# Shared-expert stage schedule around the routed slots: three groups before, one after, with explicit stage lists for each engine

A Trainium2 kernel in raw Bass, reviewed for correctness before it was run.

## The reference

~~~python
import numpy as np
import jax
import jax.numpy as jnp
def _softmax(x, axis=-1):
    return jax.nn.softmax(x, axis=axis)
def _gelu(x):
    return jax.nn.gelu(x, approximate=True)
def _silu(x):
    return jax.nn.silu(x)
def _sigmoid(x):
    return jax.nn.sigmoid(x)
def _layernorm(x, axis=-1, eps=1e-05):
    m = jnp.mean(x, axis=axis, keepdims=True)
    v = jnp.var(x, axis=axis, keepdims=True)
    return (x - m) / jnp.sqrt(v + eps)
def _scatter_add(tgt, idx, src, axis=0):
    return tgt.at[idx].add(src)
def _segment_sum(src, seg, n):
    return jax.ops.segment_sum(src, seg, n)
kernel_name = 'mk_seq_preln_d1_jaxref_r4_95ad8f'
def setup_inputs(seed: int=0):
    np.random.seed(seed)
    _w = jnp.asarray
    def _L0_attn_setup():
        import jax, jax.numpy as jnp
        import numpy as np
        B, T, D = (4, 512, 512)
        H = 8
        DK = D // H
        DV = D // H
        KCONV = 4
        L2_EPS = 1e-06
        RMS_EPS = 1e-05
        def short_conv_silu(x, w):
            t = x.shape[1]
            xp = jnp.pad(x, ((0, 0), (KCONV - 1, 0), (0, 0)))
            y = sum((xp[:, i:i + t, :] * w[:, i] for i in range(KCONV)))
            return jax.nn.silu(y)
        def l2norm(x):
            return x * jax.lax.rsqrt(jnp.sum(x * x, axis=-1, keepdims=True) + L2_EPS)
        def delta_rule(q, k, v, beta):
            q = q * q.shape[-1] ** (-0.5)
            qt = jnp.swapaxes(q, 0, 1)
            kt = jnp.swapaxes(k, 0, 1)
            vt = jnp.swapaxes(v, 0, 1)
            bt = jnp.swapaxes(beta, 0, 1)
            def step(S, inp):
                q_, k_, v_, b_ = inp
                u = b_[..., None] * (v_ - jnp.einsum('bhk,bhkv->bhv', k_, S))
                S = S + jnp.einsum('bhk,bhv->bhkv', k_, u)
                o = jnp.einsum('bhk,bhkv->bhv', q_, S)
                return (S, o)
            S0 = jnp.zeros((q.shape[0], q.shape[2], q.shape[3], v.shape[3]), q.dtype)
            _, o = jax.lax.scan(step, S0, (qt, kt, vt, bt))
            return jnp.swapaxes(o, 0, 1)
        key = jax.random.key(seed)
        ks = jax.random.split(key, 10)
        w = 0.02
        return {'hidden_states': jax.random.normal(ks[0], (B, T, D), jnp.float32), 'Wq': jax.random.normal(ks[1], (D, D), jnp.float32) * w, 'Wk': jax.random.normal(ks[2], (D, D), jnp.float32) * w, 'Wv': jax.random.normal(ks[3], (D, D), jnp.float32) * w, 'Wb': jax.random.normal(ks[4], (D, H), jnp.float32) * w, 'conv_q': jax.random.normal(ks[5], (D, KCONV), jnp.float32) * 0.3, 'conv_k': jax.random.normal(ks[6], (D, KCONV), jnp.float32) * 0.3, 'conv_v': jax.random.normal(ks[7], (D, KCONV), jnp.float32) * 0.3, 'norm_w': jnp.ones((DV,), jnp.float32), 'Wo': jax.random.normal(ks[8], (D, D), jnp.float32) * w}
    _L0_attn_in = _L0_attn_setup()
    def _L0_ffn_setup():
        import jax, jax.numpy as jnp
        import numpy as np
        H = 512
        I = 352
        E = 16
        G = 4
        TOPK_GROUP = 2
        K = 4
        SI = 2 * I
        SCALE = 1.0
        NORM = True
        B, S = (4, 128)
        def _swiglu(h):
            g, u = jnp.split(h, 2, axis=-1)
            return jax.nn.silu(g) * u
        def _combine_weights(xt, gate_w):
            T = xt.shape[0]
            scores = jax.nn.softmax(xt @ gate_w.T, axis=-1)
            group_scores = scores.reshape(T, G, E // G).max(axis=-1)
            _, gidx = jax.lax.top_k(group_scores, TOPK_GROUP)
            gmask = jnp.zeros((T, G), bool).at[jnp.arange(T)[:, None], gidx].set(True)
            emask = jnp.repeat(gmask, E // G, axis=1)
            masked = jnp.where(emask, scores, 0.0)
            w, eidx = jax.lax.top_k(masked, K)
            if NORM:
                w = w / (w.sum(-1, keepdims=True) + 1e-20)
            w = w * SCALE
            return jnp.zeros((T, E), xt.dtype).at[jnp.arange(T)[:, None], eidx].add(w)
        key = jax.random.key(seed)
        ks = jax.random.split(key, 6)
        sc = lambda fan_in: 1.0 / np.sqrt(fan_in)
        return {'x': jax.random.normal(ks[0], (B, S, H), jnp.float32), 'gate_w': jax.random.normal(ks[1], (E, H), jnp.float32) * sc(H), 'expert_up_w': jax.random.normal(ks[2], (E, 2 * I, H), jnp.float32) * sc(H), 'expert_down_w': jax.random.normal(ks[3], (E, H, I), jnp.float32) * sc(I), 'shared_up_w': jax.random.normal(ks[4], (2 * SI, H), jnp.float32) * sc(H), 'shared_down_w': jax.random.normal(ks[5], (H, SI), jnp.float32) * sc(SI)}
    _L0_ffn_in = _L0_ffn_setup()
    _d = {'L0_attn_hidden_states': _L0_attn_in['hidden_states'], 'L0_attn_Wq': _L0_attn_in['Wq'], 'L0_attn_Wk': _L0_attn_in['Wk'], 'L0_attn_Wv': _L0_attn_in['Wv'], 'L0_attn_Wb': _L0_attn_in['Wb'], 'L0_attn_conv_q': _L0_attn_in['conv_q'], 'L0_attn_conv_k': _L0_attn_in['conv_k'], 'L0_attn_conv_v': _L0_attn_in['conv_v'], 'L0_attn_norm_w': _L0_attn_in['norm_w'], 'L0_attn_Wo': _L0_attn_in['Wo'], 'L0_ffn_gate_w': _L0_ffn_in['gate_w'], 'L0_ffn_expert_up_w': _L0_ffn_in['expert_up_w'], 'L0_ffn_expert_down_w': _L0_ffn_in['expert_down_w'], 'L0_ffn_shared_up_w': _L0_ffn_in['shared_up_w'], 'L0_ffn_shared_down_w': _L0_ffn_in['shared_down_w']}
    _x0 = _d['L0_attn_hidden_states']
    _d['L0_attn_hidden_states'] = jax.random.normal(jax.random.fold_in(jax.random.key(seed), 1), (1, 2048, 512), dtype=_x0.dtype)
    del _x0
    return _d
def reference(L0_attn_hidden_states, L0_attn_Wq, L0_attn_Wk, L0_attn_Wv, L0_attn_Wb, L0_attn_conv_q, L0_attn_conv_k, L0_attn_conv_v, L0_attn_norm_w, L0_attn_Wo, L0_ffn_gate_w, L0_ffn_expert_up_w, L0_ffn_expert_down_w, L0_ffn_shared_up_w, L0_ffn_shared_down_w):
    def _L0_attn_ref(hidden_states, Wq, Wk, Wv, Wb, conv_q, conv_k, conv_v, norm_w, Wo):
        import jax, jax.numpy as jnp
        import numpy as np
        B, T, D = (4, 512, 512)
        H = 8
        DK = D // H
        DV = D // H
        KCONV = 4
        L2_EPS = 1e-06
        RMS_EPS = 1e-05
        def short_conv_silu(x, w):
            t = x.shape[1]
            xp = jnp.pad(x, ((0, 0), (KCONV - 1, 0), (0, 0)))
            y = sum((xp[:, i:i + t, :] * w[:, i] for i in range(KCONV)))
            return jax.nn.silu(y)
        def l2norm(x):
            return x * jax.lax.rsqrt(jnp.sum(x * x, axis=-1, keepdims=True) + L2_EPS)
        def delta_rule(q, k, v, beta):
            q = q * q.shape[-1] ** (-0.5)
            qt = jnp.swapaxes(q, 0, 1)
            kt = jnp.swapaxes(k, 0, 1)
            vt = jnp.swapaxes(v, 0, 1)
            bt = jnp.swapaxes(beta, 0, 1)
            def step(S, inp):
                q_, k_, v_, b_ = inp
                u = b_[..., None] * (v_ - jnp.einsum('bhk,bhkv->bhv', k_, S))
                S = S + jnp.einsum('bhk,bhv->bhkv', k_, u)
                o = jnp.einsum('bhk,bhkv->bhv', q_, S)
                return (S, o)
            S0 = jnp.zeros((q.shape[0], q.shape[2], q.shape[3], v.shape[3]), q.dtype)
            _, o = jax.lax.scan(step, S0, (qt, kt, vt, bt))
            return jnp.swapaxes(o, 0, 1)
        x = hidden_states
        q = short_conv_silu(x @ Wq, conv_q)
        k = short_conv_silu(x @ Wk, conv_k)
        v = short_conv_silu(x @ Wv, conv_v)
        b, t = (x.shape[0], x.shape[1])
        q = q.reshape(b, t, H, DK)
        k = k.reshape(b, t, H, DK)
        v = v.reshape(b, t, H, DV)
        q = l2norm(q)
        k = l2norm(k)
        beta = jax.nn.sigmoid(x @ Wb)
        o = delta_rule(q, k, v, beta)
        o = o * jax.lax.rsqrt(jnp.mean(o * o, axis=-1, keepdims=True) + RMS_EPS) * norm_w
        o = o.reshape(b, t, H * DV)
        return o @ Wo
    def _L0_ffn_ref(x, gate_w, expert_up_w, expert_down_w, shared_up_w, shared_down_w):
        import jax, jax.numpy as jnp
        import numpy as np
        H = 512
        I = 352
        E = 16
        G = 4
        TOPK_GROUP = 2
        K = 4
        SI = 2 * I
        SCALE = 1.0
        NORM = True
        B, S = (4, 128)
        def _swiglu(h):
            g, u = jnp.split(h, 2, axis=-1)
            return jax.nn.silu(g) * u
        def _combine_weights(xt, gate_w):
            T = xt.shape[0]
            scores = jax.nn.softmax(xt @ gate_w.T, axis=-1)
            group_scores = scores.reshape(T, G, E // G).max(axis=-1)
            _, gidx = jax.lax.top_k(group_scores, TOPK_GROUP)
            gmask = jnp.zeros((T, G), bool).at[jnp.arange(T)[:, None], gidx].set(True)
            emask = jnp.repeat(gmask, E // G, axis=1)
            masked = jnp.where(emask, scores, 0.0)
            w, eidx = jax.lax.top_k(masked, K)
            if NORM:
                w = w / (w.sum(-1, keepdims=True) + 1e-20)
            w = w * SCALE
            return jnp.zeros((T, E), xt.dtype).at[jnp.arange(T)[:, None], eidx].add(w)
        Bq, Sq, _ = x.shape
        xt = x.reshape(-1, H)
        cw = _combine_weights(xt, gate_w)
        out = jnp.zeros_like(xt)
        for e in range(E):
            a = _swiglu(xt @ expert_up_w[e].T)
            out = out + cw[:, e:e + 1] * (a @ expert_down_w[e].T)
        out = out + _swiglu(xt @ shared_up_w.T) @ shared_down_w.T
        return out.reshape(Bq, Sq, H)
    x = L0_attn_hidden_states
    x = x + _L0_attn_ref(_layernorm(x, axis=-1), L0_attn_Wq, L0_attn_Wk, L0_attn_Wv, L0_attn_Wb, L0_attn_conv_q, L0_attn_conv_k, L0_attn_conv_v, L0_attn_norm_w, L0_attn_Wo)
    x = x + _L0_ffn_ref(_layernorm(x, axis=-1), L0_ffn_gate_w, L0_ffn_expert_up_w, L0_ffn_expert_down_w, L0_ffn_shared_up_w, L0_ffn_shared_down_w)
    return x
_drawn_inputs = setup_inputs
def setup_inputs(seed=0):
    import zlib
    import numpy as np
    out = dict(_drawn_inputs(seed))
    spreads = {'L0_attn_norm_w': (1.0, 0.2)}
    factors = {}
    for name, (base, spread) in spreads.items():
        noise = np.random.default_rng([zlib.crc32(name.encode()), seed]).standard_normal(out[name].shape)
        drawn = base * np.exp(spread * noise) if base else spread * noise
        out[name] = jnp.asarray(drawn.astype(out[name].dtype))
    for name, factor in factors.items():
        out[name] = (out[name] * factor).astype(out[name].dtype)
    return out
~~~

## The kernel before

This version passed the check below.

Parts that the change does not touch are left out, as marked.

~~~python
from contextlib import ExitStack
import concourse.bass as bass
from concourse import mybir
F32 = mybir.dt.float32
I32 = mybir.dt.int32
ALU = mybir.AluOpType
ACT = mybir.ActivationFunctionType
AX = mybir.AxisListType
P = 128
T, D = 2048, 512
H, DH = 8, 64
NT = T // P
DC = D // P
HH = H // 2
TAPS = 4
HALO = TAPS - 1
LEVELS = 6
E = 16
LN_EPS, L2_EPS, RMS_EPS = 1e-5, 1e-6, 1e-5
I = 352
IC = [P, P, I - 2 * P]
UPW = DC * 2 * I
DNW = len(IC) * D
B = 32
BLOCKS = P // B
T_STARTS = 4
T_SIGNALS = {1: 2, 2: 2, 3: 2, 4: 2, 5: 3, 6: 1}
T_UPDATES = 2 * sum(T_SIGNALS.values())
Y_SIGNALS = {1: 1, 2: 1, 3: 1, 4: 1, 5: 2, 6: 1}
Y_COPIES = 2 * sum(Y_SIGNALS.values())
# ... lines 31 to 43 left out
class Chain:
# ... lines 45 to 54 left out
    def wait(self, k=None):
        k = self.k if k is None else k
        if k or self.started:
            self.eng.wait_ge(self.sem, self.tile.v * self.n + k)
def load_expert(eng, buf, up, down, loaded):
    eng.dma_start(buf[:, 0:UPW].rearrange("p (c n) -> p c n", c=DC),
                  up.rearrange("(c p) n -> p c n", p=P)).then_inc(loaded, 16)
    eng.dma_start(buf[:, UPW:UPW + 2 * D].rearrange("p (c n) -> p c n", c=2),
                  down[0:2 * P, :].rearrange("(c p) n -> p c n", p=P)).then_inc(loaded, 16)
    eng.dma_start(buf[0:IC[2], UPW + 2 * D:UPW + DNW], down[2 * P:I, :]).then_inc(loaded, 16)
def run_tiles(eng, step):
    a, b = (lambda v: Tile(v, 0)), (lambda v: Tile(v, 1))
# ... lines 67 to 78 left out
def attention(nc, es, x_d, wq_d, wk_d, wv_d, wb_d, cq_d, ck_d, cv_d, nw_d, wo_d, gw_d, wup_d, wdn_d, xall, lg, acc_d, xs_d,
              wsh1, s_wsh1):
    def sb(name, shape, dt=F32):
        return es.enter_context(nc.sbuf_tensor(name, shape, dt))
    def sem(name):
        return es.enter_context(nc.semaphore(name))
# ... lines 85 to 116 left out
    QT, KT, KBT = ([sb(f"{n}{i}", [P, DC, P]) for i in range(2)] for n in ("QT", "KT", "KBT"))
# ... lines 118 to 124 left out
    S = sb("S", [P, HH * DH])
    R, U = sb("R", [P, 2, HH, DH]), sb("U", [P, 2, HH, DH])
# ... lines 127 to 136 left out
    def bank(name):
        return es.enter_context(nc.psum_tensor(name, [P, D], F32))
# ... lines 139 to 186 left out
    with nc.Block() as block:
# ... lines 188 to 286 left out
        def _(act):
            cf = Chain(act, c_aF, 3)
            def xT_copy(t):
                wait_tile(act, s_xTp, t)
                wait_before(act, s_bp, t)
                act.activation(xnT[:, :, :], mats(pF[0][:, :]), ACT.Copy).then_inc(s_xnT, 1)
            def raw_copy(t, i):
                if i == 0:
# ... lines 295 to 303 left out
                wait_tile(act, s_proj, t, 3, i + 1)
                act.activation(raw[:, sec, HALO:], mats(pF[(i + 1) % 2][:, :]), ACT.Copy).then_inc(s_raw, 1)
            def silu(t, i):
                sec = slice(DC * i, DC * i + DC)
                wait_tile(act, s_conv, t, 3 * 4, 4 * i + 4)
                act.activation(sil[:, sec, :], acc[:, sec, :], ACT.Silu).then_inc(s_sil, 1)
            def tanh(t):
                wait_tile(act, s_bp, t)
                wait_before(act, s_beta, t)
                act.activation(th[:, :], pF[0][:, 0:H], ACT.Tanh, scale=0.5).then_inc(s_th, 1)
            def tok_copy(t, i):
                wait_tile(act, s_tokp, t, 3, i + 1)
                wait_before(act, s_knorm, t, 3)
                act.activation(tok[:, i, :], pF[(1, 0)[i]][:, :], ACT.Copy).then_inc(s_tok, 1)
                wait_before(act, s_ss, t, 2)
                act.activation(sq[:, i, :], pF[(1, 0)[i]][:, :], ACT.Square).then_inc(s_sq, 1)
            def back_copy(t, i):
# ... lines 321 to 323 left out
                act.activation(dst[:, :, :], mats(pF[i % 2][:, :]), ACT.Copy,
                               scale=DH ** -0.5 if i == 0 else 1.0).then_inc(s_qkT, 1)
            def ab_copy(t, hf):
                wait_tile(act, s_D1, t, 2, hf + 1)
                wait_before(act, s_Z, t, 2 * LEVELS)
                wait_before(act, s_T0, t, T_STARTS)
                for b in range(BLOCKS):
                    rows = slice(B * b, B * b + B)
                    act.activation(AB[hf][rows, :, rows], mats(pZ[hf][rows, :])[:, :, rows], ACT.Copy).then_inc(s_AB, 1)
            def a56_copy(t, hf):
                wait_before(act, s_Z, t, 2 * LEVELS)
                for b in (0, 2):
                    rows, cols = slice(B * b, B * b + B), slice(B * b + B, B * b + 2 * B)
                    act.activation(A5[hf][rows, :, cols], mats(pZ[hf][rows, :])[:, :, cols], ACT.Copy).then_inc(s_AT, 1)
                act.activation(A6[hf][:, :, :], mats(pZ[hf][0:DH, :])[:, :, DH:P], ACT.Copy).then_inc(s_AT, 1)
            def y_copy(t, k, hf):
                wait_tile(act, s_Y, t, 2 * LEVELS, 2 * k - 1 + hf)
# ... lines 341 to 344 left out
                if k < 5:
                    act.activation(Yst[hf][:, :, :], stack(pY[hf][:, :]), ACT.Copy).then_inc(s_Ys, 1)
                elif k == 5:
                    for b in (1, 3):
                        rows, cols = slice(B * b, B * b + B), slice(B * (b - 1), B * b)
                        act.activation(Y5[hf][rows, :, cols], stack(pY[hf][rows, :]), ACT.Copy).then_inc(s_Ys, 1)
                else:
                    act.activation(Y6[hf][DH:P, :, :], mats(pY[hf][DH:P, :])[:, :, 0:DH], ACT.Copy)\
# ... lines 353 to 358 left out
            def o_copy(t):
                wait_tile(act, s_Op, t)
                wait_before(act, s_oTp, t)
                for hf in range(2):
                    o = heads(pZ[hf][:, 0:HH * DH])
                    act.activation(by_half(osb, hf), o, ACT.Copy).then_inc(s_O, 1)
                    act.activation(by_half(osq, hf), o, ACT.Square).then_inc(s_O, 1)
            def oT_copy(t):
                wait_tile(act, s_oTp, t)
                wait_before(act, s_yp, t)
                act.activation(oT[:, :, :], mats(pF[1][:, :]), ACT.Copy).then_inc(s_oT, 1)
            def x2T_copy(t):
                wait_tile(act, s_x2Tp, t)
                wait_before(act, s_lgp, t)
                wait_before(act, s_hu, t)
                act.activation(x2g[:, :, :], mats(pF[0][:, :]), ACT.Copy).then_inc(s_x2nT, 1)
            def keep_x2n(t):
                wait_tile(act, s_x2n, t)
                act.activation(xall[:, t.v, :], x2n[:, :], ACT.Copy).then_inc(s_xkeep, 1)
            def shared_silu(t):
                wait_tile(act, s_hg, t)
                wait_before(act, s_ha, t)
                act.activation(ssg[:, :, :], mats(pZ[0][:, 0:len(IC) * P]), ACT.Silu).then_inc(s_hs, 1)
            def step(t, nxt, prev, old):
                if t:
# ... lines 384 to 425 left out
        def _(pe):
# ... lines 427 to 454 left out
            def to_tokens(t, i):
                wait_tile(pe, s_sil, t, 3, i + 1)
                if i == 0:
                    wait_tile(pe, s_raw, t, 3, 3)
                elif i == 1:
                    wait_tile(pe, s_th, t)
                else:
                    wait_tile(pe, s_sq, t, 2, 1)
                for c in range(DC):
                    mm = pe.transpose(pF[(1, 0, 1)[i]][:, c * P:(c + 1) * P], sil[:, DC * i + c, :], ident[:, :])
                mm.then_inc(s_tokp, 1)
            def to_channels(t, i):
                src = (qn, kn[t.par], nkb)[i]
                wait_tile(pe, s_knorm, t, 3, i + 1)
                if i == 0:
                    wait_tile(pe, s_sq, t, 2, 2)
                elif i == 1:
                    wait_tile(pe, s_vb, t)
                else:
                    wait_tile(pe, s_qkT, t, 3, 1)
                for c in range(DC):
# ... lines 476 to 494 left out
            def level_y(t, k, hf):
                if k == 1:
                    wait_tile(pe, s_T0, t, T_STARTS, 2 * hf + 2)
                else:
                    wait_tile(pe, s_Ys, t, Y_COPIES, through(Y_SIGNALS, k - 1, hf))
                    wait_tile(pe, s_T, t, T_UPDATES, through(T_SIGNALS, k - 1, hf, 1))
# ... lines 501 to 505 left out
                for n in range(HH):
                    if k < LEVELS:
                        mm = pe.matmul(in_turn(pY[hf][:, n * P:(n + 1) * P]), (AB if k < 5 else A5)[hf][:, n, :],
                                       repeated(Tst[hf][:, n, :]), start=True, stop=True)
                    else:
                        mm = pe.matmul(pY[hf][DH:P, n * P:n * P + DH], A6[hf][:, n, :], T64[hf][:, n, :],
                                       start=True, stop=True)
                mm.then_inc(s_Y, 1)
            def level_z(t, k, hf):
                wait_tile(pe, s_Ys, t, Y_COPIES, through(Y_SIGNALS, k, hf))
                if k == 1:
                    wait_tile(pe, s_PT, t, 2, hf + 1)
                else:
                    wait_tile(pe, s_T, t, T_UPDATES, through(T_SIGNALS, k - 1, hf))
                if k == LEVELS:
                    settle(pe)
                for n in range(HH):
                    if k < 5:
                        mm = pe.matmul(in_turn(pZT[hf][:, n * P:(n + 1) * P]), TiT[hf][:, n, :], repeated(Yst[hf][:, n, :]),
                                       start=True, stop=True)
                    elif k == 5:
                        pe.matmul(in_turn(pZT[hf][:, n * P:n * P + 2 * B]), TiT[hf][:, n, :],
                                  repeated(Y5[hf][:, n, 0:B], 2), start=True, stop=True)
                        mm = pe.matmul(in_turn(pZT[hf][:, n * P + 2 * B:(n + 1) * P]),
                                       Y5[hf][:, n, :],
                                       TiT[hf][:, n, :].rearrange("p (g o m) -> p g o m", g=2, o=2)[:, :, 1],
                                       start=True, stop=True)
                    else:
                        mm = pe.matmul(pZT[hf][0:DH, n * P + DH:(n + 1) * P], Y6[hf][DH:P, n, :],
                                       TiT[hf][DH:P, n, DH:P], start=True, stop=True)
                mm.then_inc(s_Z, 1)
            def state_out(t):
                wait_tile(pe, s_Ys, t, Y_COPIES)
                if isinstance(t.v, int) and t.v == 0:
                    pe.wait_ge(s_S0, 1)
                else:
                    wait_before(pe, s_S, t)
                for hf in range(2):
# ... lines 544 to 608 left out
            def shared_up(t, part):
                if isinstance(t.v, int) and t.v == 0:
                    pe.wait_ge(s_wsh, 3 * 16)
                for c in range(len(IC)):
                    for k in range(DC):
                        lo = 2 * I * k + I * part + P * c
# ... lines 615 to 617 left out
            def shared_gate(t, cur, prev):
                wait_tile(pe, s_x2nT, t)
                if cur:
                    wait_tile(pe, s_AT, cur, 2 * 3, 3)
                elif prev:
                    wait_tile(pe, s_O, prev, 4)
                shared_up(t, 0)
# ... lines 625 to 629 left out
            def shared_down(t, newer):
                wait_tile(pe, s_ha, t)
                if newer:
                    wait_tile(pe, s_x2nT, newer)
                for c in range(len(IC)):
                    mm = pe.matmul(pF[0][:, :], sa[0:IC[c], c, :], wsh[0:IC[c], UPW + D * c:UPW + D * (c + 1)],
                                   start=(c == 0), stop=(c == len(IC) - 1))
                mm.then_inc(s_hd, 1)
            pe.wait_ge(s_const, 5)
# ... lines 639 to 707 left out
        def _(dve):
# ... lines 709 to 739 left out
            def ln1_stats(t):
                fr.begin(t)
                if isinstance(t.v, int) and t.v < 2:
                    dve.wait_ge(s_xload, 16 if t.v == 0 else 4 * 16)
                fr.wait(0)
                wait_before(dve, s_xn, t)
# ... lines 746 to 758 left out
            def conv(t, i, half):
# ... lines 760 to 767 left out
                for j in range(TAPS - 1):
                    for c in cs:
# ... lines 770 to 773 left out
                        if j < TAPS - 2:
                            last[c] = fr.done(ins)
                        else:
                            ins.then_inc(s_conv, 1)
            def betas(t):
# ... lines 779 to 817 left out
            def update_t(t, k, hf):
                wait_tile(dve, s_Z, t, 2 * LEVELS, 2 * k - 1 + hf)
                if k == 1:
                    wait_tile(dve, s_T0, t, T_STARTS, 2 * hf + 2)
                else:
                    wait_tile(dve, s_T, t, T_UPDATES, through(T_SIGNALS, k - 1, hf))
                if k < 5:
# ... lines 825 to 830 left out
                    dve.copy_predicated(blocks(TiT[hf][:, :, :]),
                                        blocks(m_up[:, k:k + 1, :]).to_broadcast([P, HH, BLOCKS, B]),
                                        over_blocks(ZTs[hf][:, :, :])).then_inc(s_T, 1)
                elif k == 5:
                    wait_tile(dve, s_T64, t, 2 * 2, 2 * (hf + 1))
                    dve.tensor_copy(T64[hf][B:2 * B, :, 0:B], stack(pZT[hf][B:2 * B, :])).then_inc(s_T, 1)
                    for g in range(2):
                        rows = slice(DH * g, DH * g + B)
                        dve.tensor_copy(TiT[hf][rows, :, DH * g + B:DH * g + 2 * B],
                                        mats(pZT[hf][rows, :])[:, :, (2 + g) * B:(3 + g) * B])\
                           .then_inc(s_T, 1)
                else:
                    dve.tensor_copy(TiT[hf][0:DH, :, DH:P], mats(pZT[hf][0:DH, :])[:, :, DH:P]).then_inc(s_T, 1)
            def make_r(t):
# ... lines 845 to 888 left out
            def shared_gated(t):
                wait_tile(dve, s_hs, t)
                wait_tile(dve, s_hu, t)
                wait_before(dve, s_hd, t)
                dve.tensor_tensor(sa[:, :, :], ssg[:, :, :], mats(pZ[1][:, 0:len(IC) * P]), ALU.mult).then_inc(s_ha, 1)
            def shared_add(t):
                wait_tile(dve, s_hd, t)
# ... lines 896 to 945 left out
G, TOPG, K = 4, 2, 4
NE = E + 2
NQ = K * T // P + E - 1
assert NQ % 2 == 1
NS = 3
def routing(nc, es, counts, scratch, lg, wsel, pos, qslot, qexp, tiles_to, s_pos, s_routed):
    def sb(name, shape, dt=F32):
        return es.enter_context(nc.sbuf_tensor(name, shape, dt))
    used = [0]
    def part(*shape):
# ... lines 956 to 959 left out
        used[0] += size
        return ap.rearrange("p (a b) -> p a b", b=shape[1]) if len(shape) == 2 else ap
    mx, sm = part(NT), part(NT)
    z, sc = part(NT, E), part(NT, E)
# ... lines 964 to 971 left out
    qf, q3 = sb("qf", [1, NQ]), sb("q3", [1, NQ])
    pre, tot = counts[:, 0:NT * E], counts[:, NT * E:2 * NT * E]
    s_z, s_e, s_d, s_k, s_sel, s_cnt = (es.enter_context(nc.semaphore(n)) for n in (
        "z_ready", "exp_done", "route_chain", "route_consts", "sel_ready", "counts_psum"))
# ... lines 976 to 980 left out
    def route_pool(pool):
# ... lines 982 to 986 left out
        pool.affine_select(out=before[:, :], in_=before[:, :], compare_op=ALU.is_gt, fill=0.0,
                           base=0, pattern=[[1, P]], channel_multiplier=-1).then_inc(s_k, 1)
    def route_pe(pe):
        pe.wait_ge(s_k, 4)
        pe.wait_ge(s_sel, 1)
# ... lines 992 to 994 left out
    def route_dve(dve, between):
# ... lines 996 to 1055 left out
        for j in range(K):
# ... lines 1057 to 1060 left out
            link(dve.tensor_reduce(wsel[:, :, j], cmp_[:, :, :], AX.X, ALU.add))
        dve.tensor_copy(pos[:, :, :], pj[:, :, :]).then_inc(s_pos, 1)
        dve.wait_ge(s_k, 4)
        link(dve.tensor_tensor(qc[:, :, :], qi[:, :].unsqueeze(2).to_broadcast([1, NQ, E]),
# ... lines 1065 to 1072 left out
        dve.tensor_copy(qslot[:, :], q3[:, :]).then_inc(s_routed, 1)
    return route_act, route_pool, route_pe, route_dve
def experts(nc, es, wup_d, wdn_d, xs_d, ys_d, acc_d, xall, lg, wsel, pos, qslot, qexp, tiles_to, wsh1, s_wsh1, out):
    N = 512
    NG = T // N
    TPG = N // P
    def sb(name, shape, dt=F32):
        return es.enter_context(nc.sbuf_tensor(name, shape, dt))
    def sem(name):
        return es.enter_context(nc.semaphore(name))
# ... lines 1083 to 1086 left out
    gath = [both[:, K * D * i:K * D * (i + 1)].rearrange("p (k d) -> p k d", d=D) for i in range(2)]
    xg = [sb(f"xg{i}", [P, DC, N]) for i in range(2)]
    ssg = [sb(f"ssg{i}", [P, N]) for i in range(2)]
    sa = [sb(f"sa{i}", [P, len(IC), N]) for i in range(2)]
    xs = [sb(f"xs{i}", [P, D]) for i in range(2)]
    xsT = [sb(f"xsT{i}", [P, DC, P]) for i in range(2)]
    g, a = sb("g", [P, I]), sb("a", [P, I])
    aT = sb("aT", [P, len(IC), P])
    y = [sb(f"y{i}", [P, D]) for i in range(2)]
    def bank(n):
        return es.enter_context(nc.psum_tensor(n, [P, N], F32))
    pG, pU = [bank(f"pG{i}") for i in range(2)], [bank(f"pU{i}") for i in range(2)]
    pD = [bank(f"pD{i}") for i in range(TPG)]
    pX, pA, pYq = pD[0], pD[1], pD[2]
    s_w, s_accl, s_id = sem("weights_loaded"), sem("acc_loaded"), sem("ident_ready")
    s_xgp, s_xg = sem("group_turned_psum"), sem("group_turned")
    s_scat = sem("rows_scattered")
    s_xl, s_ys = [sem(f"slots_loaded{i}") for i in range(2)], [sem(f"slots_stored{i}") for i in range(2)]
    s_xTp, s_xT, s_gp, s_g, s_up, s_a, s_aTp, s_aT, s_yp, s_y = (sem(n) for n in (
        "slotsT_psum", "slotsT_ready", "gate_psum", "gate_silu", "up_psum", "gated_ready", "gatedT_psum",
        "gatedT_ready", "y_psum2", "y_ready"))
    s_sup, s_ssg, s_sa, s_sdn, s_sacc = (sem(n) for n in (
        "shared_up_psum", "shared_silu", "shared_gated", "shared_down_psum", "shared_added"))
    s_gath = [sem(f"rows_gathered{i}") for i in range(2)]
    s_comb, s_cch, s_out = sem("combined"), sem("combine_chain"), sem("out_stored")
    FRONT_AT = (32, 48, 62, 76)
    front, tail = range(0, NG // 2), range(NG // 2, NG)
    DNF = TPG * NG // 2
    def wup(k):
        return wsh1[:, 2 * I * k:2 * I * (k + 1)]
    def wdn(c):
        return wsh1[:, UPW + D * c:UPW + D * (c + 1)]
    def run_slots(eng, body):
        body(0, 0)
        body(1, 1)
        with eng.Fori(1, (NQ - 3) // 2) as pair:
            body(2 * pair, 0)
            body(2 * pair + 1, 1)
        body(NQ - 3, 0)
        body(NQ - 2, 1)
        body(NQ - 1, 0)
        body(NQ, 1)
    def first(q):
        return isinstance(q, int) and q == 0
    def last(q):
        return isinstance(q, int) and q >= NQ - 1
    def end(q):
        return isinstance(q, int) and q == NQ
    def wait_pos(eng, s, value):
        if not (isinstance(value, int) and value <= 0):
            eng.wait_ge(s, value)
    s_pos, s_routed = sem("pos_ready"), sem("routed")
    route_act, route_pool, route_pe, route_dve = routing(nc, es, pD[0], both, lg, wsel, pos, qslot, qexp, tiles_to,
                                                         s_pos, s_routed)
    with nc.Block() as block:
        @block.sync
        def _(sp):
            xv = xs_d.rearrange("(q p) d -> q p d", p=P)
            yv = ys_d.rearrange("(q p) d -> q p d", p=P)
            for i in range(NG):
                sp.dma_start(acc[:, TPG * i:TPG * i + TPG, :], acc_d.rearrange("(t p) d -> p t d", p=P)
                             [:, TPG * i:TPG * i + TPG, :]).then_inc(s_accl, 16)
                sp.wait_ge(s_accl, 16 * (i + 1))
            sp.wait_ge(s_scat, 16 * NT * K)
# ... lines 1151 to 1166 left out
        def _(pool):
# ... lines 1168 to 1172 left out
            load_expert(pool, w[:, 0], wup_d[0], wdn_d[0], s_w)
            pool.wait_ge(s_pos, 1)
            for i in range(NT):
                for j in range(K):
                    pool.indirect_dma_start(out=xs_d[:, :], out_offset=bass.IndirectOffsetOnAxis(
                        ap=pos[:, i, j:j + 1], axis=0), in_=xall[:, i, :], in_offset=None).then_inc(s_scat, 16)
            for s in range(1, E):
                pool.wait_ge(s_w, 48 * s)
                if s < NS:
                    load_expert(pool, w[:, s], wup_d[s], wdn_d[s], s_w)
                    continue
                if s == NS:
                    pool.wait_ge(s_routed, 1)
                done = pool.value_load(tiles_to[0:1, s - NS:s - NS + 1], min_val=1, max_val=NQ)
                pool.wait_ge(s_yp, done)
                pool.nop(nofuse=True)
                pool.wait_ge(s_id, 2)
                load_expert(pool, w[:, s % NS], wup_d[s], wdn_d[s], s_w)
            for par in range(2):
                pool.wait_ge(s_ys[par], 16 * ((NQ + 1 - par) // 2))
            for i in range(NT):
                if i >= 2:
                    pool.wait_ge(s_comb, i - 1)
                for j in range(K):
                    pool.indirect_dma_start(out=gath[i % 2][:, j, :], out_offset=None, in_=ys_d[:, :],
                                            in_offset=bass.IndirectOffsetOnAxis(ap=pos[:, i, j:j + 1], axis=0))\
                        .then_inc(s_gath[i % 2], 16)
        @block.scalar
        def _(act):
            def shared(groups):
                for gr in groups:
                    for i in range(TPG):
                        act.wait_ge(s_xgp, TPG * gr + i + 1)
                        if gr >= 2:
                            act.wait_ge(s_sup, len(IC) * (gr - 1))
                        act.activation(xg[gr % 2][:, :, P * i:P * i + P],
                                       pD[i][:, :].rearrange("p (c n) -> p c n", c=DC), ACT.Copy).then_inc(s_xg, 1)
                for gr in groups:
                    for c in range(len(IC)):
                        u, m = len(IC) * gr + c, IC[c]
                        wait_pos(act, s_sa, u - 1)
                        act.wait_ge(s_sup, u + 1)
                        act.activation(ssg[u % 2][0:m, :], pG[u % 2][0:m, :], ACT.Silu).then_inc(s_ssg, 1)
            def turned_rows(q, par):
                act.wait_ge(s_xTp, q + 1)
                wait_pos(act, s_up, q - 1)
                act.activation(xsT[par][:, :, :], pX[:, :].rearrange("p (c n) -> p c n", c=DC), ACT.Copy)\
                   .then_inc(s_xT, 1)
            def body(q, par):
                if first(q):
                    turned_rows(0, 0)
                if not first(q):
                    act.wait_ge(s_aTp, q)
                    wait_pos(act, s_yp, q - 1)
                    act.activation(aT[:, 0:2, :], pA[:, 0:2 * P].rearrange("p (c n) -> p c n", c=2), ACT.Copy)\
                       .then_inc(s_aT, 1)
                    act.activation(aT[0:IC[2], 2, :], pA[0:IC[2], 2 * P:3 * P], ACT.Copy).then_inc(s_aT, 1)
                if not last(q):
                    turned_rows(q + 1, 1 - par)
                if not end(q):
                    act.wait_ge(s_gp, q + 1)
                    wait_pos(act, s_a, q)
                    act.activation(g[:, :], pG[0][:, 0:I], ACT.Silu).then_inc(s_g, 1)
                if not first(q):
                    act.wait_ge(s_yp, q)
                    if not (isinstance(q, int) and q < 3):
                        act.wait_ge(s_ys[1 - par], (q - 1 - (1 - par)) * 8)
                    act.activation(y[1 - par][:, :], pYq[:, :], ACT.Copy).then_inc(s_y, 1)
            route_act(act)
            shared(front)
            run_slots(act, body)
            shared(tail)
        @block.vector
        def _(dve):
            comb = [0]
            def gated(gr, c):
                u, m = len(IC) * gr + c, IC[c]
                if c == 0:
                    wait_pos(dve, s_sdn, TPG * (gr - 1))
                dve.wait_ge(s_ssg, u + 1)
                dve.tensor_tensor(sa[gr % 2][0:m, c, :], ssg[u % 2][0:m, :], pU[u % 2][0:m, :], ALU.mult)\
                   .then_inc(s_sa, 1)
            def accumulate(gr, i):
                j = TPG * gr + i
                dve.wait_ge(s_sdn, j + 1)
                dve.wait_ge(s_accl, 16 * (gr + 1))
                dve.tensor_tensor(acc[:, j, :], acc[:, j, :], pD[i][:, :], ALU.add).then_inc(s_sacc, 1)
            def combine(i):
                dve.wait_ge(s_gath[i % 2], 16 * K * (i // 2 + 1))
                dve.wait_ge(s_sacc, i + 1)
                for j in range(K):
                    ins = dve.scalar_tensor_tensor(out=acc[:, i, :], in0=gath[i % 2][:, j, :],
                                                   scalar=wsel[:, i, j:j + 1], in1=acc[:, i, :],
                                                   op0=ALU.mult, op1=ALU.add)
                    if j < K - 1:
                        comb[0] += 1
                        ins.then_inc(s_cch, 1)
                        dve.wait_ge(s_cch, comb[0])
                    else:
                        ins.then_inc(s_comb, 1)
            def front_between(links):
                if links in FRONT_AT:
                    gated(*divmod(FRONT_AT.index(links), len(IC)))
            def shared(groups):
                combined = 0
                for gr in groups:
                    for c in range(len(IC)):
                        if groups is front and len(IC) * gr + c < len(FRONT_AT):
                            continue
                        gated(gr, c)
                        if groups is tail:
                            combine(combined)
                            combined += 1
                for gr in groups:
                    for i in range(TPG):
                        accumulate(gr, i)
                        if groups is tail:
                            combine(combined)
                            combined += 1
                if groups is tail:
                    for i in range(combined, NT):
                        combine(i)
            def body(q, par):
                if not end(q):
                    dve.wait_ge(s_g, q + 1)
                    dve.wait_ge(s_up, q + 1)
                    wait_pos(dve, s_aTp, q)
                    dve.tensor_tensor(a[:, :], g[:, :], pU[0][:, 0:I], ALU.mult).then_inc(s_a, 1)
            route_dve(dve, front_between)
            shared(front)
            run_slots(dve, body)
            shared(tail)
        @block.tensor
        def _(pe):
            def shared(groups):
                def turn(gr):
                    for i in range(TPG):
                        wait_pos(pe, s_xg, TPG * (gr - 1) + i + 1)
                        if gr == tail[0]:
                            pe.wait_ge(s_sacc, DNF)
                        for c in range(DC):
                            mm = pe.transpose(pD[i][:, c * P:(c + 1) * P], xall[:, TPG * gr + i, c * P:(c + 1) * P],
                                              ident[:, :])
                        mm.then_inc(s_xgp, 1)
                def up(gr):
                    pe.wait_ge(s_xg, TPG * (gr + 1))
                    for c in range(3):
                        u, m = 3 * gr + c, IC[c]
                        wait_pos(pe, s_sa, u - 1)
                        for p, off in ((pG[u % 2], 0), (pU[u % 2], I)):
                            for k in range(DC):
                                mm = pe.matmul(p[0:m, :], wup(k)[:, off + P * c:off + P * c + m],
                                               xg[gr % 2][:, k, :], start=(k == 0), stop=(k == DC - 1))
                        mm.then_inc(s_sup, 1)
                def down(gr):
                    pe.wait_ge(s_sa, 3 * (gr + 1))
                    for i in range(TPG):
                        pe.wait_ge(s_xg, TPG * groups[-1] + i + 1)
                        wait_pos(pe, s_sacc, TPG * (gr - 1) + i + 1)
                        for c in range(3):
                            m = IC[c]
                            mm = pe.matmul(pD[i][:, :], sa[gr % 2][0:m, c, P * i:P * i + P],
                                           wdn(c)[0:m, :], start=(c == 0), stop=(c == 2))
                        mm.then_inc(s_sdn, 1)
                for gr in groups:
                    turn(gr)
                up(groups[0])
                if groups is front:
                    pe.wait_ge(s_xg, TPG * len(groups))
                    route_pe(pe)
                for gr in groups[1:]:
                    up(gr)
                if groups is front:
                    pe.wait_ge(s_pos, 1)
                for gr in groups:
                    down(gr)
            def turn_rows(q, par):
                pe.wait_ge(s_xl[par], (q - par) * 8 + 16)
                wait_pos(pe, s_xT, q)
                for c in range(DC):
                    mm = pe.transpose(pX[:, c * P:(c + 1) * P], xs[par][:, c * P:(c + 1) * P], ident[:, :])
                mm.then_inc(s_xTp, 1)
            def body(q, par):
                if first(q):
                    turn_rows(0, 0)
                if not end(q):
                    slot = pe.value_load(qslot[0:1, bass.ds(q, 1)], min_val=0, max_val=NS - 1)
                    expert = pe.value_load(qexp[0:1, bass.ds(q, 1)], min_val=0, max_val=E - 1)
                if not first(q):
                    before = pe.value_load(qslot[0:1, bass.ds(q - 1, 1)], min_val=0, max_val=NS - 1)
                    down = w[:, bass.ds(before, 1), :]
                    pe.wait_ge(s_a, q)
                    wait_pos(pe, s_aT, 2 * (q - 1))
                    for c in range(3):
                        mm = pe.transpose(pA[0:IC[c], c * P:(c + 1) * P], a[:, P * c:P * c + IC[c]], ident[:, :])
                    mm.then_inc(s_aTp, 1)
                if not last(q):
                    turn_rows(q + 1, 1 - par)
                if not end(q):
# ... lines 1372 to 1374 left out
                    for k in range(DC):
                        mm = pe.matmul(pG[0][:, 0:I], xsT[par][:, k, :], w[:, bass.ds(slot, 1), 2 * I * k:2 * I * k + I],
                                       start=(k == 0), stop=(k == DC - 1))
                    mm.then_inc(s_gp, 1)
                if not first(q):
                    pe.wait_ge(s_aT, 2 * q)
                    wait_pos(pe, s_y, q - 1)
                    for c in range(3):
                        m = IC[c]
                        mm = pe.matmul(pYq[:, :], aT[0:m, c, :], down[0:m, :, UPW + D * c:UPW + D * (c + 1)],
                                       start=(c == 0), stop=(c == 2))
                    mm.then_inc(s_yp, 1)
                if not end(q):
                    wait_pos(pe, s_a, q)
                    for k in range(DC):
                        mm = pe.matmul(pU[0][:, 0:I], xsT[par][:, k, :],
                                       w[:, bass.ds(slot, 1), 2 * I * k + I:2 * I * (k + 1)],
                                       start=(k == 0), stop=(k == DC - 1))
                    mm.then_inc(s_up, 1)
            pe.wait_ge(s_wsh1, 48)
            pe.wait_ge(s_id, 2)
            shared(front)
            pe.wait_ge(s_sacc, DNF)
            pe.wait_ge(s_routed, 1)
            run_slots(pe, body)
            pe.wait_ge(s_y, NQ)
            shared(tail)
def program(nc, x, wq, wk, wv, wb, cq, ck, cv, nw, wo, gw, wup, wdn, out):
    with ExitStack() as es:
        xall = es.enter_context(nc.sbuf_tensor("xall", [P, NT, D], F32))
        lg = es.enter_context(nc.sbuf_tensor("lg", [P, NT, E], F32))
        wsel = es.enter_context(nc.sbuf_tensor("wsel", [P, NT, K], F32))
        pos = es.enter_context(nc.sbuf_tensor("pos", [P, NT, K], I32))
        qslot = es.enter_context(nc.sbuf_tensor("qslot", [1, NQ], I32))
        qexp = es.enter_context(nc.sbuf_tensor("qexp", [1, NQ], I32))
        tiles_to = es.enter_context(nc.sbuf_tensor("tiles_to", [1, E], I32))
        xs_d = nc.dram_tensor("slot_rows", (NQ * P, D), F32, kind="Internal").ap()
        wsh1 = es.enter_context(nc.sbuf_tensor("wsh1", [P, UPW + DNW], F32))
        s_wsh1 = es.enter_context(nc.semaphore("shared_w1_loaded"))
        acc_d = nc.dram_tensor("partial_sums", (T, D), F32, kind="Internal").ap()
        ys_d = nc.dram_tensor("slot_results", (NQ * P, D), F32, kind="Internal").ap()
        with ExitStack() as inner:
            attention(nc, inner, x, wq, wk, wv, wb, cq, ck, cv, nw, wo, gw, wup, wdn, xall, lg, acc_d, xs_d, wsh1, s_wsh1)
        with ExitStack() as inner:
            experts(nc, inner, wup, wdn, xs_d, ys_d, acc_d, xall, lg, wsel, pos, qslot, qexp, tiles_to, wsh1, s_wsh1, out)
_INS = ['L0_attn_hidden_states', 'L0_attn_Wq', 'L0_attn_Wk', 'L0_attn_Wv', 'L0_attn_Wb', 'L0_attn_conv_q',
        'L0_attn_conv_k', 'L0_attn_conv_v', 'L0_attn_norm_w', 'L0_attn_Wo']
def kernel(**inputs):
# ... lines 1423 to 1427 left out
    laid['gate_T'] = np.asarray(inputs['L0_ffn_gate_w']).T
    up, down = np.asarray(inputs['L0_ffn_expert_up_w']), np.asarray(inputs['L0_ffn_expert_down_w'])
    sup, sdown = np.asarray(inputs['L0_ffn_shared_up_w']), np.asarray(inputs['L0_ffn_shared_down_w'])
    halves = sup.reshape(2, 2, I, D).transpose(1, 0, 2, 3).reshape(2, 2 * I, D)
    laid['up_T'] = np.concatenate([up, halves]).transpose(0, 2, 1)
    laid['down_T'] = np.concatenate([down.transpose(0, 2, 1), sdown.T.reshape(2, I, D)])
    arrays, args = {}, []
    for n, a in laid.items():
        a = np.ascontiguousarray(a)
        arrays[f"in_{n}"] = a
        args.append(nc.dram_tensor(f"in_{n}", a.shape, mybir.dt.from_np(a.dtype), kind="ExternalInput").ap())
    args.append(nc.dram_tensor("out_0", (1, T, D), F32, kind="ExternalOutput").ap())
# ... lines 1440 to 1443 left out
~~~

## The change

The shared-expert work of a third 512-token group moves ahead of the routed slot loop, so only one group remains for the tail. The order of turn, up, counts and down stages is written out in `FRONT` and `TAIL`, which ScalarE, VectorE and TensorE all walk. The third group's transposes reuse the `pD` banks once group 0's down products have been added, and its up stage runs before the second group's down stage. In the tail the VectorE work is spread again, with two combines after each gating and one after each accumulate.

~~~diff
--- before.py
+++ after.py
@@ -1108,11 +1108,16 @@
     s_sup, s_ssg, s_sa, s_sdn, s_sacc = (sem(n) for n in (
         "shared_up_psum", "shared_silu", "shared_gated", "shared_down_psum", "shared_added"))
     s_gath = [sem(f"rows_gathered{i}") for i in range(2)]
     s_comb, s_cch, s_out = sem("combined"), sem("combine_chain"), sem("out_stored")
+    COMBINE_AT = {"up": 2, "down": 1}
     FRONT_AT = (32, 48, 62, 76)
-    front, tail = range(0, NG // 2), range(NG // 2, NG)
-    DNF = TPG * NG // 2
+    front, tail = range(0, NG - 1), range(NG - 1, NG)
+    FRONT = (("turn", 0), ("turn", 1), ("up", 0), ("counts", 0), ("up", 1), ("down", 0), ("turn", 2), ("up", 2),
+             ("down", 1), ("down", 2))
+    TAIL = (("turn", 3), ("up", 3), ("down", 3))
+    assert NG == 4
+    DNF = TPG * len(front)
     def wup(k):
         return wsh1[:, 2 * I * k:2 * I * (k + 1)]
     def wdn(c):
         return wsh1[:, UPW + D * c:UPW + D * (c + 1)]
@@ -1198,22 +1203,27 @@
                                             in_offset=bass.IndirectOffsetOnAxis(ap=pos[:, i, j:j + 1], axis=0))\
                         .then_inc(s_gath[i % 2], 16)
         @block.scalar
         def _(act):
-            def shared(groups):
-                for gr in groups:
-                    for i in range(TPG):
-                        act.wait_ge(s_xgp, TPG * gr + i + 1)
-                        if gr >= 2:
-                            act.wait_ge(s_sup, len(IC) * (gr - 1))
-                        act.activation(xg[gr % 2][:, :, P * i:P * i + P],
-                                       pD[i][:, :].rearrange("p (c n) -> p c n", c=DC), ACT.Copy).then_inc(s_xg, 1)
-                for gr in groups:
-                    for c in range(len(IC)):
-                        u, m = len(IC) * gr + c, IC[c]
-                        wait_pos(act, s_sa, u - 1)
-                        act.wait_ge(s_sup, u + 1)
-                        act.activation(ssg[u % 2][0:m, :], pG[u % 2][0:m, :], ACT.Silu).then_inc(s_ssg, 1)
+            def turned(gr):
+                for i in range(TPG):
+                    act.wait_ge(s_xgp, TPG * gr + i + 1)
+                    if gr >= 2:
+                        act.wait_ge(s_sup, len(IC) * (gr - 1))
+                    act.activation(xg[gr % 2][:, :, P * i:P * i + P],
+                                   pD[i][:, :].rearrange("p (c n) -> p c n", c=DC), ACT.Copy).then_inc(s_xg, 1)
+            def silu(gr):
+                for c in range(len(IC)):
+                    u, m = len(IC) * gr + c, IC[c]
+                    wait_pos(act, s_sa, u - 1)
+                    act.wait_ge(s_sup, u + 1)
+                    act.activation(ssg[u % 2][0:m, :], pG[u % 2][0:m, :], ACT.Silu).then_inc(s_ssg, 1)
+            def shared(stages):
+                for stage, gr in stages:
+                    if stage == "turn":
+                        turned(gr)
+                    elif stage == "up":
+                        silu(gr)
             def turned_rows(q, par):
                 act.wait_ge(s_xTp, q + 1)
                 wait_pos(act, s_up, q - 1)
                 act.activation(xsT[par][:, :, :], pX[:, :].rearrange("p (c n) -> p c n", c=DC), ACT.Copy)\
@@ -1238,11 +1248,11 @@
                     if not (isinstance(q, int) and q < 3):
                         act.wait_ge(s_ys[1 - par], (q - 1 - (1 - par)) * 8)
                     act.activation(y[1 - par][:, :], pYq[:, :], ACT.Copy).then_inc(s_y, 1)
             route_act(act)
-            shared(front)
+            shared(FRONT)
             run_slots(act, body)
-            shared(tail)
+            shared(TAIL)
         @block.vector
         def _(dve):
             comb = [0]
             def gated(gr, c):
@@ -1272,25 +1282,21 @@
                         ins.then_inc(s_comb, 1)
             def front_between(links):
                 if links in FRONT_AT:
                     gated(*divmod(FRONT_AT.index(links), len(IC)))
-            def shared(groups):
+            def shared(stages):
                 combined = 0
-                for gr in groups:
-                    for c in range(len(IC)):
-                        if groups is front and len(IC) * gr + c < len(FRONT_AT):
-                            continue
-                        gated(gr, c)
-                        if groups is tail:
-                            combine(combined)
-                            combined += 1
-                for gr in groups:
-                    for i in range(TPG):
-                        accumulate(gr, i)
-                        if groups is tail:
-                            combine(combined)
-                            combined += 1
-                if groups is tail:
+                for stage, gr in stages:
+                    for n in range({"up": len(IC), "down": TPG}.get(stage, 0)):
+                        if stage == "down":
+                            accumulate(gr, n)
+                        elif len(IC) * gr + n >= len(FRONT_AT):
+                            gated(gr, n)
+                        if stages is TAIL:
+                            for _ in range(COMBINE_AT[stage]):
+                                combine(combined)
+                                combined += 1
+                if stages is TAIL:
                     for i in range(combined, NT):
                         combine(i)
             def body(q, par):
                 if not end(q):
@@ -1298,19 +1304,19 @@
                     dve.wait_ge(s_up, q + 1)
                     wait_pos(dve, s_aTp, q)
                     dve.tensor_tensor(a[:, :], g[:, :], pU[0][:, 0:I], ALU.mult).then_inc(s_a, 1)
             route_dve(dve, front_between)
-            shared(front)
+            shared(FRONT)
             run_slots(dve, body)
-            shared(tail)
+            shared(TAIL)
         @block.tensor
         def _(pe):
-            def shared(groups):
+            def shared(stages):
+                groups = front if stages is FRONT else tail
                 def turn(gr):
                     for i in range(TPG):
                         wait_pos(pe, s_xg, TPG * (gr - 1) + i + 1)
-                        if gr == tail[0]:
-                            pe.wait_ge(s_sacc, DNF)
+                        wait_pos(pe, s_sacc, TPG * (gr - 2) + i + 1 if gr < tail[0] else DNF)
                         for c in range(DC):
                             mm = pe.transpose(pD[i][:, c * P:(c + 1) * P], xall[:, TPG * gr + i, c * P:(c + 1) * P],
                                               ident[:, :])
                         mm.then_inc(s_xgp, 1)
@@ -1326,27 +1332,27 @@
                         mm.then_inc(s_sup, 1)
                 def down(gr):
                     pe.wait_ge(s_sa, 3 * (gr + 1))
                     for i in range(TPG):
-                        pe.wait_ge(s_xg, TPG * groups[-1] + i + 1)
+                        pe.wait_ge(s_xg, TPG * (gr if gr == groups[-1] else gr + 1) + i + 1)
                         wait_pos(pe, s_sacc, TPG * (gr - 1) + i + 1)
                         for c in range(3):
                             m = IC[c]
                             mm = pe.matmul(pD[i][:, :], sa[gr % 2][0:m, c, P * i:P * i + P],
                                            wdn(c)[0:m, :], start=(c == 0), stop=(c == 2))
                         mm.then_inc(s_sdn, 1)
-                for gr in groups:
-                    turn(gr)
-                up(groups[0])
-                if groups is front:
-                    pe.wait_ge(s_xg, TPG * len(groups))
-                    route_pe(pe)
-                for gr in groups[1:]:
-                    up(gr)
-                if groups is front:
-                    pe.wait_ge(s_pos, 1)
-                for gr in groups:
-                    down(gr)
+                for stage, gr in stages:
+                    if stage == "turn":
+                        turn(gr)
+                    elif stage == "up":
+                        up(gr)
+                    elif stage == "down":
+                        if gr == 0:
+                            pe.wait_ge(s_pos, 1)
+                        down(gr)
+                    else:
+                        pe.wait_ge(s_xg, TPG * 2)
+                        route_pe(pe)
             def turn_rows(q, par):
                 pe.wait_ge(s_xl[par], (q - par) * 8 + 16)
                 wait_pos(pe, s_xT, q)
                 for c in range(DC):
@@ -1392,14 +1398,14 @@
                                        start=(k == 0), stop=(k == DC - 1))
                     mm.then_inc(s_up, 1)
             pe.wait_ge(s_wsh1, 48)
             pe.wait_ge(s_id, 2)
-            shared(front)
+            shared(FRONT)
             pe.wait_ge(s_sacc, DNF)
             pe.wait_ge(s_routed, 1)
             run_slots(pe, body)
             pe.wait_ge(s_y, NQ)
-            shared(tail)
+            shared(TAIL)
 def program(nc, x, wq, wk, wv, wb, cq, ck, cv, nw, wo, gw, wup, wdn, out):
     with ExitStack() as es:
         xall = es.enter_context(nc.sbuf_tensor("xall", [P, NT, D], F32))
         lg = es.enter_context(nc.sbuf_tensor("lg", [P, NT, E], F32))
~~~

## The check

The check is the build for the chip, then a run in the instruction-level simulator with its race detector on. The run must end, and the outputs must be finite and agree with the reference within bounds. The ways it can end:

A. it passes
B. a data race: two accesses to the same memory (SBUF, PSUM or DRAM) that nothing orders, a PSUM bank conflict among them
C. a semaphore race: a wait that different increments can meet, or an increment or clear that is not ordered with a wait and can change what the wait sees
D. deadlock or hang: instructions wait on each other for ever, whether the build finds the cycle, the simulator stops, or the run times out
E. NaN or inf turns up in an output or on the way
F. wrong values: finite, but they differ from the reference by more than the check allows
G. a read of memory that was never written or still holds another tile's data, or an access out of bounds
H. the build refuses the kernel: no space, an operand or instruction that the hardware rules do not allow, or a check of the builder such as low-precision accumulation
I. the chip stops the program with an error

## The review, before the run

The riskiest area is the four `pD` banks. They serve in turn as transpose output, count matrix, down output and slot scratch, and now change role more often before the slots.

**pD in the front.** TensorE runs turn 0, turn 1, up 0, counts, up 1, down 0, turn 2, up 2, down 1, down 2.
- Turn 1 waits `s_xg` 1..4. Counts waits `s_xg >= 8`, as before.
- Down 0 waits `s_pos`, so the counts in `pD[0]` have been consumed. With `groups[-1] == 2` it also waits `s_xg` 5..8, the copies of turn 1.
- Turn 2 overwrites down 0's results. It waits `TPG * (gr - 2) + i + 1`, which is `s_sacc` 1..4, so each bank has been read by `accumulate(0, i)`.
- Down 1 waits `TPG * (gr + 1) + i + 1`, which is `s_xg` 9..12, the copies of turn 2.
- Down 2 takes the `gr == groups[-1]` branch. It waits `s_xg` 9..12 again and `s_sacc` 5..8.

Every change of engine on a bank has a wait behind it. This matters because the Trainium skill's PSUM page says two engines in one bank and quadrant collide even on different addresses.

**xg.** `turned(2)` rewrites `xg[0]` after `s_sup >= 3`, when up 0 has finished. `turned(3)` rewrites `xg[1]` after `s_sup >= 6`, when up 1 has finished. Up 2 and up 3 wait `s_xg` 12 and 16.

**sa.** `gated(2, 0)` waits `s_sdn >= 4`, so down 0 has read `sa[0]`. `gated(3, 0)` waits 8, so down 1 has read `sa[1]`. Down waits `s_sa` 3, 6, 9 and 12.

**pG, pU, ssg.** These alternate on `u % 2`. Up and Silu wait `s_sa >= u - 1`, so `gated(u - 2)` has consumed both the `pU` bank and the `ssg` buffer. That gating had itself waited for the Silu that read `pG`. This holds for u = 6..8 in the front and 9..11 in the tail.

**Cycles among engines.** VectorE does the four gatings inside routing, then gated(1,1), gated(1,2), four accumulates of group 0, three gatings of group 2, then the accumulates of groups 1 and 2.
- Accumulate 0 needs down 0, which needs only `s_sa >= 3`, `s_pos` and earlier copies.
- ScalarE runs silu 1 before `turned(2)`. Silu 1 needs up 1, which precedes down 0 on TensorE.
- Gated(2, n) needs up 2. Up 2 needs turn 2, and turn 2 needs accumulate 0, which comes earlier on VectorE.
- Down 1 waits for `s_sa >= 6`, already reached.

No cycle forms. The skip `len(IC) * gr + n >= len(FRONT_AT)` omits exactly u = 0..3, the ones done at `FRONT_AT`.

**Entry to the slots.** `DNF` is 12. Front accumulates give exactly 12, so `pe.wait_ge(s_sacc, DNF)` is reachable. It protects `pX`, `pA` and `pYq`. The last front use of `pG[0]` and `pU[0]` is now u = 8, and down 2's `s_sa >= 9` orders it.

**Tail.** Turn 3 follows `s_y >= NQ` and waits `s_xg` 9..12 and `s_sacc` 12. Up 3 reuses `pG[0]` at u = 10. The slot loop's last reads are ordered by the final body's `s_a >= NQ` wait. Down 3 waits `s_xg` 13..16 and `s_sacc` 9..12.

**Combines.** The tail does 3·2 + 4·1 = 10, then the remaining six, so 16 in all. Combines 0..9 need `s_sacc` of at most 10, already 12. Combines 10..15 follow all 16 accumulates. `gath` reuse still goes through `s_comb` and `s_gath`, and one accumulate or combine touches only its own slice of `acc`.

**Initial data.** `accumulate(2, i)` waits `s_accl >= 48`; SP loads all four groups before its other work. `xall` and `wsh1` stay resident and are only read in the visible code of this phase.

**Python and numerics.** `stages is TAIL` and `stages is FRONT` compare the same tuple objects. "counts" gives zero VectorE trips and no ScalarE work. Tile shapes, allocations and matmul start/stop flags do not change, and the arithmetic is the same per token.

The least trusted place is down's conditional `s_xg` threshold together with turn's new `s_sacc` threshold. Both come out right for all four groups.

Chances: A 93%, B 3%, C 0.5%, D 2%, E 0.3%, F 0.5%, G 0.3%, H 0.3%, I 0.1%.

Forecast: A

## The result

The version passed the check.

## Which parts matter

Each of these was run through the same check:

- the change without its part at lines 1202 to 1244 (from `def shared(groups):`) of the kernel before: deadlocked ("DeadlockException: Deadlock detected! / simulate(): machine quiescent with 49 timeline(s) still parked — deadlock: /   core 0 I-7859: parked on SemWait { wait: SyncWait { sync_type: semaphore, id: 189, ant_name: Some("rows_scattered"), wait_mode: sem_ge_imm, wait_value: Some(1024), wait_reg: None }, receive_overhead_ns: 0 }")
- the change without its part at lines 1330 to 1348 (from `pe.wait_ge(s_xg, TPG * groups[-1] + i + 1)`) of the kernel before: deadlocked ("DeadlockException: Deadlock detected! / simulate(): machine quiescent with 27 timeline(s) still parked — deadlock: /   core 0 I-7859: parked on SemWait { wait: SyncWait { sync_type: semaphore, id: 189, ant_name: Some("rows_scattered"), wait_mode: sem_ge_imm, wait_value: Some(1024), wait_reg: None }, receive_overhead_ns: 0 }")

## Why

The risk is four `pD` banks changing role more often and three engines walking the same stage order. Each hand-over has a count behind it.

**Turn 2 over down 0's results.** `wait_pos(pe, s_sacc, TPG * (gr - 2) + i + 1 if gr < tail[0] else DNF)` gives 1 to 4 for group 2. Each bank is therefore rewritten only after `accumulate(0, i)` has read it. For groups 0 and 1 the value is at most 0, so no wait is issued. Dropping this wait would let a TensorE write meet a VectorE read of the same bank (not run).

**Down over the turned copies.** `TPG * (gr if gr == groups[-1] else gr + 1) + i + 1` asks for `s_xg` 5 to 8 at down 0, 9 to 12 at downs 1 and 2, and 13 to 16 at down 3. Each is the copy of the latest turn issued before that down. The old `groups[-1]` would ask for 9 at down 0. That count needs turn 2, which follows down 0 on TensorE, so by reading it could not be met (not run alone).

**ScalarE's order.** `FRONT` places silu 0 and silu 1 before the copies of turn 2. The run without the part from `def shared(groups):` shows the need.
- In its code order ScalarE then has the copies of groups 0, 1 and 2 first and the first Silu after them. TensorE still has up 0 before turn 2.
- ScalarE waits for `s_xgp` 9, whose increment is in turn 2.
- TensorE parks earlier, in up 0 at u = 2, on `wait_pos(pe, s_sa, u - 1)`, which is `s_sa >= 1`.
- That count comes from `gated(0, 0)` on VectorE, which waits for the first Silu, and that Silu stands behind ScalarE's wait.

**TensorE's order.** The run without the part from `pe.wait_ge(s_xg, TPG * groups[-1] + i + 1)` also deadlocked.
- In code order TensorE then has turns 0, 1 and 2 before up 0 and before down 0.
- Turn 2 gets its `s_xg >= 5` and then waits for `s_sacc >= 1`.
- That increment is `accumulate(0, 0)`, which needs `s_sdn >= 1` from down 0, later on TensorE itself.

In both runs the tool prints SP's wait on `rows_scattered` for 1024, which is `16 * NT * K`. By reading, this is a consequence. VectorE stalls in the gatings placed inside routing, `s_pos` is not raised, GpSimd does not scatter, and SP waits.

**Buffers and counts.** `gated(2, 0)` waits for `s_sdn >= 4` before rewriting `sa[0]`, and `turned(2)` waits for `s_sup >= 3` before rewriting `xg[0]`. Slot entry waits for `DNF` = 12, and the front accumulates supply exactly 12. The tail makes 3·2 + 4·1 = 10 combines and then the remaining six.

**What the evidence does not settle.** The tool text names one of 49 and one of 27 parked waits, so both chains are traced by reading. The second run parks before any down, so it shows the need for the new stage order but not for the new `s_xg` threshold. `turn`'s new `s_sacc` wait and the VectorE stage walk were not left out in any run shown. Some lines, such as the three before the slot gate matmul, are not printed.

## On a chip

Nothing shown was run on a chip, so real timing and `PSUM_COLLISION` there stay open. The Trainium skill's page "PSUM — Partial Sum Buffer" says the hardware does not arbitrate two engines on one bank and quadrant, so the `pD` hand-overs rest wholly on the semaphore counts in the code.

## The review in hindsight

The review was right, and the deciding step was its check for cycles among engines. It stated that "ScalarE runs silu 1 before `turned(2)`" and that turn 2 "needs accumulate 0, which comes earlier on VectorE". The first deadlocked run breaks the first of these orderings: it puts ScalarE's Silu behind the copies of turn 2. The second run breaks the TensorE order that the review listed: it puts turn 2 ahead of down 0, which accumulate 0 needs.

It gave the least trust to "down's conditional `s_xg` threshold together with turn's new `s_sacc` threshold". The second run left out the first of these together with the stage loop. It would park at the second, before any down is reached, so neither threshold was tested alone. The numbers the review gave for both agree with the code.

It traced `sa`, `xg`, `pG`, `pU` and `ssg` by u and by group, and counted `DNF` and the combines. No real flaw shows.

## What to carry to other kernels

When a pipeline's stages are reordered, write each engine's stage list side by side and check every wait against what the producing engine has issued before it; leaving one engine on the old order deadlocked in both runs here. When a bank is reused sooner, a new wait for its reader can be met only if whatever work on the waiting engine feeds that reader comes before the wait. Trace a deadlock back from the wait the tool prints, since it may lie far downstream of the cycle.
